# Two layers: linear attention with routed experts, then softmax attention with experts

A Trainium2 kernel in Tile, and a series of changes to it. Each change is traced through the code, then its result is given.

The kernel keeps 4096 tokens as eight SBUF tiles `xs[g]` of 512 tokens and runs two layers over them. In the `l0` block each group is normalised and routed, `place()` scatters the token rows into the DRAM tile `x_sorted` by expert, and `expert_tile(m)` loads 256 rows with one expert's weights and stores the result through `ysr[m]` into `y_sorted`. `combine(g)` then gathers four rows per token by `slots` and adds them, weighted by `wks`, into `xs[g]`. The `l1` block runs softmax attention and the second expert layer per group from its own pools. Most dependencies recorded for each tile, including the DRAM tiles, become semaphore waits (two TensorE instructions get queue order only), and a tile's slot is released when every instruction that accesses it is done.

## The inputs

The reference program's inputs, by name, type and shape:

~~~text
L0_attn_x: float32 [16, 256, 256]
L0_attn_w_qkv: float32 [768, 256]
L0_attn_w_swiglu: float32 [2048, 256]
L0_attn_w_out: float32 [256, 1024]
L0_ffn_gate_w: float32 [256, 32]
L0_ffn_e_bias: float32 [32]
L0_ffn_Wu: float32 [32, 256, 128]
L0_ffn_Wd: float32 [32, 128, 256]
L0_ffn_Wsu: float32 [256, 512]
L0_ffn_Wsd: float32 [512, 256]
L1_attn_Wq_w: float32 [256, 256]
L1_attn_Wq_b: float32 [256]
L1_attn_Wo_w: float32 [256, 256]
L1_attn_Wo_b: float32 [256]
L1_attn_rms_w: float32 [256]
L1_ffn_gate_w: float32 [8, 256]
L1_ffn_gate_b: float32 [8]
L1_ffn_w1: bfloat16 [8, 176, 256]
L1_ffn_w2: bfloat16 [8, 256, 176]
L1_ffn_w3: bfloat16 [8, 176, 256]
L1_ffn_sw1: bfloat16 [176, 256]
L1_ffn_sw2: bfloat16 [256, 176]
L1_ffn_sw3: bfloat16 [176, 256]
~~~

## The kernel

This version passes the check below.

~~~python
from contextlib import ExitStack
import concourse.bass as bass
import concourse.tile as tile
from concourse import mybir
from concourse._compat import with_exitstack
F32 = mybir.dt.float32
I32 = mybir.dt.int32
BF16 = mybir.dt.bfloat16
U32 = mybir.dt.uint32
AF = mybir.ActivationFunctionType
ALU = mybir.AluOpType
AX = mybir.AxisListType
PSUM = bass.MemoryType.PSUM
P = 128
D = 256
KC = D // P
B, S = 16, 256
T = B * S
GT = 512
NG = T // GT
TT = GT // P
F0 = 1024
NF0 = F0 // P
E0, I0 = 32, 128
NGR, TOPG, TOPK0 = 4, 2, 4
SI = 512
NSI = SI // P
H, DK = 16, 16
E1, I1, TOPK1 = 8, 176, 2
F1 = (E1 + 1) * I1
NF1 = -(-F1 // P)
ET = 256
ES = ET // P
MT = (T * TOPK0 + E0 * (ET - 1)) // ET
LN_EPS = 1e-5
RMS_EPS = 1.1920929e-07
NEG = -1e30
C_ID, C_TRI, C_ONE, C_MASK = 0, 128, 256, 384
C_COS, C_SIN, C_EO, C_LT, C_IOTA = 640, 672, 704, 706, 722
C_ROW = 754
C_END = 755
def constants():
    import numpy as np
    c = np.zeros((P, C_END), np.float32)
    r = np.arange(P)
    c[:, C_ID : C_ID + P] = np.eye(P)
    c[:, C_TRI : C_TRI + P] = r[:, None] <= r[None, :]
    c[:, C_ONE : C_ONE + P] = 1.0
    c[:, C_MASK + P : C_MASK + 2 * P] = np.where(r[None, :] <= r[:, None], 0.0, NEG)
    f = np.float32
    inv = f(1.0) / np.power(f(10000.0), np.arange(0, DK, 2, dtype=f) / f(DK))
    ang = np.arange(S, dtype=f)[:, None] * inv[None, :]
    cos, sin = np.cos(ang).astype(f), np.sin(ang).astype(f)
    both = np.concatenate([cos, cos], 1).reshape(2, P, DK)
    turn = np.concatenate([-sin, sin], 1).reshape(2, P, DK)
    c[:, C_COS : C_COS + 32] = both.transpose(1, 0, 2).reshape(P, 32)
    c[:, C_SIN : C_SIN + 32] = turn.transpose(1, 0, 2).reshape(P, 32)
    c[:, C_EO] = 0.25 * ((r // DK) % 2 == 0)
    c[:, C_EO + 1] = 0.25 * ((r // DK) % 2 == 1)
    i = np.arange(NGR)
    c[:, C_LT : C_LT + 16] = (i[None, :] < i[:, None]).reshape(1, 16)
    c[:, C_IOTA : C_IOTA + 32] = np.arange(32)
    c[:, C_ROW] = r
    sel = np.zeros((E1 + 1, NF1 * P), np.float32)
    sel[np.arange(F1) // I1, np.arange(F1)] = 1.0
    return c, sel
@with_exitstack
def two_layers(
    ctx: ExitStack,
    tc: tile.TileContext,
    x, w_qkv, w_sw, w_out, gate0, e_bias, wud, wsu, wsd,
    wq, bq, wo, bo, rms_w, gate1, gate_b, w1, w2, w3,
    consts, esel, out,
):
    nc = tc.nc
    xg = x.rearrange("(g t p) d -> g p t d", p=P, t=TT)
    og = out.rearrange("(g t p) d -> g p t d", p=P, t=TT)
    def kc_rows(ap):
        return ap.rearrange("(k p) n -> p k n", p=P)
    const = ctx.enter_context(tc.tile_pool(name="const", bufs=1))
    xpool = ctx.enter_context(tc.tile_pool(name="xres", bufs=1))
    wres = ctx.enter_context(tc.tile_pool(name="wres", bufs=1))
    cst = const.tile([P, C_END], F32, name="cst")
    nc.sync.dma_start(cst, consts)
    xs = [xpool.tile([P, TT, D], F32, tag=f"x{g}", name=f"x{g}") for g in range(NG)]
    nc.sync.dma_start(xs[0], xg[0])
    ident = cst[:, C_ID : C_ID + P]
    tri = cst[:, C_TRI : C_TRI + P]
    ones = cst[:, C_ONE : C_ONE + P]
    mask = cst[:, C_MASK : C_MASK + 2 * P]
    wqkvsu_t = wres.tile([P, KC, 3 * D + SI], F32, tag="wA", name="wqkvsu")
    nc.sync.dma_start(wqkvsu_t[:, :, : 3 * D], kc_rows(w_qkv))
    g0_t = const.tile([P, KC, E0], F32, name="g0")
    nc.sync.dma_start(g0_t, kc_rows(gate0))
    eb_t = const.tile([P, E0], F32, name="eb")
    nc.sync.dma_start(eb_t, e_bias.partition_broadcast(P))
    wsw_t = wres.tile([P, KC, 2 * F0], F32, tag="wB", name="wsw")
    nc.sync.dma_start(wsw_t, kc_rows(w_sw))
    nc.sync.dma_start(wqkvsu_t[:, :, 3 * D :], kc_rows(wsu))
    wdn_t = wres.tile([P, NF0 + NSI, D], F32, tag="wC", name="wdn")
    nc.sync.dma_start(wdn_t[:, :NF0, :], kc_rows(w_out))
    nc.sync.dma_start(wdn_t[:, NF0:, :], kc_rows(wsd))
    tri_b = const.tile([P, P], BF16, name="tri_b")
    nc.vector.tensor_copy(tri_b, tri)
    ones_b = const.tile([P, P], BF16, name="ones_b")
    nc.vector.tensor_copy(ones_b, ones)
    def rsqrt(pool, v, n, tag):
        y = pool.tile([P, n], F32, tag=f"{tag}y", name=f"{tag}y")
        t = pool.tile([P, n], F32, tag=f"{tag}t", name=f"{tag}t")
        yi = y.bitcast(I32)
        nc.vector.tensor_scalar(yi, v.bitcast(I32), 1, None, ALU.arith_shift_right)
        nc.vector.tensor_scalar(yi, yi, -1.0, float(0x5F3759DF), ALU.mult, ALU.add)
        for _ in range(4):
            nc.vector.tensor_tensor(t, y, y, ALU.mult)
            nc.vector.scalar_tensor_tensor(t, t, -0.5, v, ALU.mult, ALU.mult)
            nc.vector.scalar_tensor_tensor(y, t, 1.5, y, ALU.add, ALU.mult)
        return y
    def norms(work, ps, xt, xnT, keep=None):
        st = work.tile([P, TT, 6], F32, tag="st", name="st")
        mv = work.tile([P, TT, 2], F32, tag="mv", name="mv")
        for t in range(TT):
            nc.vector.bn_stats(st[:, t, :], xt[:, t, :])
            nc.vector.bn_aggr(mv[:, t, :], st[:, t, :])
        var = work.tile([P, TT], F32, tag="var", name="var")
        nc.vector.tensor_scalar(var, mv[:, :, 1], LN_EPS, None, ALU.add)
        rstd = rsqrt(work, var, TT, "ln")
        ssq = work.tile([P, TT], F32, tag="ssq", name="ssq")
        xns = []
        for t in range(TT):
            xn = keep[:, t, :] if keep is not None else work.tile([P, D], F32, tag="xn", name="xn")
            nc.vector.tensor_scalar(
                xn, xt[:, t, :], mv[:, t, 0:1], rstd[:, t : t + 1], ALU.subtract, ALU.mult
            )
            junk = work.tile([P, D], F32, tag="junk", name="junk")
            nc.scalar.activation(junk, xn, AF.Square, accum_out=ssq[:, t : t + 1])
            nc.gpsimd.tensor_tensor(xt[:, t, :], xt[:, t, :], xn, ALU.add)
            xns.append(xn)
        for k in range(KC):
            tp = ps.tile([P, TT, P], F32, tag="a", name="tp")
            for t in range(TT):
                nc.tensor.transpose(tp[:, t, :], xns[t][:, k * P : (k + 1) * P], ident)
            flat = tp.rearrange("p t n -> p (t n)")
            if k % 2:
                nc.scalar.copy(xnT[:, k, :], flat)
            else:
                nc.vector.tensor_copy(xnT[:, k, :], flat)
        ms = work.tile([P, TT], F32, tag="ms", name="ms")
        nc.vector.tensor_scalar(ms, ssq, 1.0 / D, RMS_EPS, ALU.mult, ALU.add)
        return rsqrt(work, ms, TT, "rms")
    def matmul_k(ps_ap, lhs, rhs):
        for k in range(KC):
            nc.tensor.matmul(ps_ap, lhsT=lhs(k), rhs=rhs(k), start=(k == 0), stop=(k == KC - 1))
    def one_hot(work, fi, n, k, tag):
        oh = work.tile([P, TT * k, n], F32, tag=f"{tag}oh", name=f"{tag}oh", bufs=1)
        nc.vector.tensor_tensor(
            oh,
            cst[:, C_IOTA : C_IOTA + n].unsqueeze(1).to_broadcast([P, TT * k, n]),
            fi.unsqueeze(2).to_broadcast([P, TT * k, n]),
            ALU.is_equal,
        )
        return oh
    def chosen(work, key, n, k, tag, fi=None):
        m8 = work.tile([P, TT, 8], F32, tag=f"{tag}m8", name=f"{tag}m8")
        i8 = work.tile([P, TT, 8], U32, tag=f"{tag}i8", name=f"{tag}i8")
        for t in range(TT):
            nc.vector.max(m8[:, t, :], key[:, t, :])
            nc.vector.max_index(i8[:, t, :], m8[:, t, :], key[:, t, :])
        if fi is None:
            fi = work.tile([P, TT * k], F32, tag=f"{tag}fi", name=f"{tag}fi")
        nc.vector.tensor_copy(fi.rearrange("p (t k) -> p t k", k=k), i8[:, :, :k])
        oh = one_hot(work, fi, n, k, tag)
        sel = work.tile([P, TT, n], F32, tag=f"{tag}sel", name=f"{tag}sel")
        nc.vector.tensor_reduce(
            sel, oh.rearrange("p (t k) n -> p t n k", k=k), AX.X, ALU.add
        )
        return sel, oh
    def add_back(work, ps, oT, xt, dst, bias=None):
        sbs = []
        for k in range(KC):
            sb = work.tile([P, GT], F32, tag="h", name="osb", bufs=4)
            if bias is not None:
                nc.scalar.activation(sb, oT[k], AF.Identity, bias=bias[:, k : k + 1])
            elif k % 2:
                nc.scalar.copy(sb, oT[k])
            else:
                nc.vector.tensor_copy(sb, oT[k])
            sbs.append(sb)
        for j in range(TT // 2):
            tp = ps.tile([P, 2, D], F32, tag="a", name="tpo")
            for t in range(2):
                for k in range(KC):
                    c = (2 * j + t) * P
                    nc.tensor.transpose(
                        tp[:, t, k * P : (k + 1) * P], sbs[k][:, c : c + P], ident
                    )
            s = slice(2 * j, 2 * j + 2)
            nc.vector.tensor_tensor(dst[:, s, :], xt[:, s, :], tp, ALU.add)
    dram = ctx.enter_context(tc.tile_pool(name="dram", bufs=1, space=bass.MemoryType.DRAM))
    y_sorted = dram.tile([MT * ET, D], F32, name="y_sorted")
    wks = const.tile([P, NG * TT * TOPK0], F32, name="wks")
    slots = const.tile([P, NG * TT * TOPK0], U32, name="slots")
    def combine(g):
        n = TT * TOPK0
        for t in range(TT):
            for k in range(TOPK0):
                c = g * n + t * TOPK0 + k
                y = const.tile([P, D], F32, tag="yk", name="yk", bufs=4)
                nc.gpsimd.indirect_dma_start(
                    out=y,
                    out_offset=None,
                    in_=y_sorted,
                    in_offset=bass.IndirectOffsetOnAxis(ap=slots[:, c : c + 1], axis=0),
                )
                xt = xs[g][:, t, :]
                nc.vector.scalar_tensor_tensor(xt, y, wks[:, c : c + 1], xt, ALU.mult, ALU.add)
    with ExitStack() as l0:
        keep = l0.enter_context(tc.tile_pool(name="keep", bufs=1))
        work = l0.enter_context(tc.tile_pool(name="work0", bufs=2))
        ps = l0.enter_context(tc.tile_pool(name="ps0", bufs=4, space=PSUM))
        for g in range(1, NG):
            nc.sync.dma_start(xs[g], xg[g])
        xns = [keep.tile([P, TT, D], F32, tag=f"xn{g}", name=f"xn{g}") for g in range(NG)]
        xnTs = {}
        firsts = keep.tile([P, NG * TT * TOPK0], F32, name="firsts")
        ranks = keep.tile([P, NG * TT, E0], F32, name="ranks")
        count = keep.tile([P, E0], BF16, name="count")
        nc.vector.memset(count, 0.0)
        eid = keep.tile([1, P], I32, name="eid")
        x_sorted = dram.tile([MT * ET, D], F32, name="x_sorted")
        xsr = x_sorted.rearrange("(m s p) d -> m p s d", p=P, s=ES)
        ysr = y_sorted.rearrange("(m s p) d -> m p s d", p=P, s=ES)
        zero = const.tile([P, D], F32, tag="yk", name="zero", bufs=4)
        nc.gpsimd.memset(zero, 0.0)
        FILL = 10 * ES
        zeros = x_sorted.rearrange("(r p) d -> p r d", p=P)
        for m in range(0, MT * ES, FILL):
            n = min(FILL, MT * ES - m)
            nc.sync.dma_start(zeros[:, m : m + n, :], zero.unsqueeze(1).to_broadcast([P, n, D]))
        wudr = wud.rearrange("(e p) n -> e p n", p=P)
        def route0(g, xnT):
            lg = ps.tile([P, TT, E0], F32, tag="a", name="lg")
            for t in range(TT):
                matmul_k(
                    lg[:, t, :], lambda k: xnT[:, k, t * P : (t + 1) * P], lambda k: g0_t[:, k, :]
                )
            sc = work.tile([P, TT, E0], F32, tag="sc", name="sc")
            nc.scalar.activation(sc, lg, AF.Exp, scale=-1.0)
            nc.vector.tensor_scalar(sc, sc, 1.0, None, ALU.add)
            nc.vector.reciprocal(sc, sc)
            sfc = work.tile([P, TT, E0], F32, tag="sfc", name="sfc", bufs=1)
            nc.vector.tensor_tensor(
                sfc, sc, eb_t.unsqueeze(1).to_broadcast([P, TT, E0]), ALU.add
            )
            g8 = work.tile([P, TT * NGR, 8], F32, tag="g8", name="g8", bufs=1)
            grp = sfc.rearrange("p t (g e) -> p (t g) e", g=NGR)
            for i in range(TT * NGR):
                nc.vector.max(g8[:, i, :], grp[:, i, :])
            gs = work.tile([P, TT, NGR], F32, tag="gs", name="gs", bufs=1)
            nc.vector.tensor_tensor(
                gs.rearrange("p t g -> p (t g)"), g8[:, :, 0], g8[:, :, 1], ALU.add
            )
            four = [P, TT, NGR, NGR]
            rival = gs.unsqueeze(2).to_broadcast(four)
            own = gs.unsqueeze(3).to_broadcast(four)
            ge = work.tile(four, F32, tag="ge", name="ge", bufs=1)
            gt = work.tile(four, F32, tag="gt", name="gt", bufs=1)
            nc.vector.tensor_tensor(ge, rival, own, ALU.is_ge)
            nc.vector.tensor_tensor(gt, rival, own, ALU.is_gt)
            lt = cst[:, C_LT : C_LT + 16].unsqueeze(1).to_broadcast([P, TT, 16])
            gef, gtf = (a.rearrange("p t i j -> p t (i j)") for a in (ge, gt))
            nc.vector.tensor_tensor(gef, gef, lt, ALU.mult)
            nc.vector.tensor_tensor(gtf, gtf, gef, ALU.max)
            rank = work.tile([P, TT * NGR], F32, tag="rank", name="rank", bufs=1)
            nc.vector.tensor_reduce(
                rank, gt.rearrange("p t i j -> p (t i) j"), AX.X, ALU.add
            )
            nc.vector.tensor_scalar(rank, rank, TOPG - 0.5, None, ALU.is_lt)
            nc.vector.tensor_tensor(
                grp, grp, rank.unsqueeze(2).to_broadcast([P, TT * NGR, 8]), ALU.mult
            )
            nc.vector.tensor_scalar(sfc, sfc, 0.0, None, ALU.add)
            n = TT * TOPK0
            sel, oh = chosen(work, sfc, E0, TOPK0, "r0", firsts[:, g * n : (g + 1) * n])
            oh4 = oh.rearrange("p (t k) n -> p t k n", k=TOPK0)
            nc.vector.tensor_tensor(
                oh4,
                oh4,
                sc.unsqueeze(2).to_broadcast([P, TT, TOPK0, E0]),
                ALU.mult,
            )
            wk = wks[:, g * n : (g + 1) * n]
            nc.vector.tensor_reduce(wk, oh, AX.X, ALU.add)
            wk3 = wk.rearrange("p (t k) -> p t k", k=TOPK0)
            ws = work.tile([P, TT], F32, tag="ws", name="ws")
            nc.vector.tensor_reduce(ws, wk3, AX.X, ALU.add)
            nc.vector.tensor_scalar(ws, ws, 1e-20, None, ALU.add)
            nc.vector.reciprocal(ws, ws)
            nc.vector.tensor_scalar(ws, ws, 2.5, None, ALU.mult)
            nc.vector.tensor_tensor(
                wk3, wk3, ws.unsqueeze(2).to_broadcast([P, TT, TOPK0]), ALU.mult
            )
            selb = work.tile([P, TT, E0], BF16, tag="selb", name="selb")
            nc.vector.tensor_copy(selb, sel)
            rk = ps.tile([P, TT, E0], F32, tag="a", name="rk")
            for t in range(TT):
                nc.tensor.matmul(rk[:, t, :], lhsT=tri_b, rhs=selb[:, t, :], start=True, stop=False)
                nc.tensor.matmul(rk[:, t, :], lhsT=ones_b, rhs=count, start=False, stop=True)
                nc.vector.tensor_tensor(count, count, selb[:, t, :], ALU.add)
            nc.scalar.copy(ranks[:, g * TT : (g + 1) * TT, :], rk)
        def place():
            tot = ps.tile([P, E0], F32, tag="a", name="tot")
            nc.tensor.matmul(tot, lhsT=ones_b, rhs=count, start=True, stop=True)
            ni = work.tile([P, E0], I32, tag="ni", name="ni")
            nc.vector.tensor_scalar(ni, tot, float(ET - 1), None, ALU.add)
            nc.vector.tensor_scalar(ni, ni, ET.bit_length() - 1, None, ALU.arith_shift_right)
            tiles = work.tile([P, E0], F32, tag="tiles", name="tiles", bufs=1)
            nc.vector.tensor_copy(tiles, ni)
            end = tiles
            step = 1
            while step < E0:
                nxt = work.tile([P, E0], F32, tag="end", name="end")
                nc.vector.tensor_copy(nxt[:, :step], end[:, :step])
                nc.vector.tensor_tensor(
                    nxt[:, step:], end[:, step:], end[:, : E0 - step], ALU.add
                )
                end = nxt
                step *= 2
            base = work.tile([P, E0], F32, tag="base", name="base", bufs=1)
            nc.vector.tensor_tensor(base, end, tiles, ALU.subtract)
            nc.vector.tensor_scalar(base, base, float(ET), -1.0, ALU.mult, ALU.add)
            past = work.tile([P, E0], F32, tag="past", name="past", bufs=1)
            nc.vector.tensor_scalar(
                past, end, cst[:, C_ROW : C_ROW + 1], None, ALU.is_le
            )
            ecol = work.tile([P, 1], F32, tag="ecol", name="ecol", bufs=1)
            nc.vector.tensor_reduce(ecol, past, AX.X, ALU.add)
            nc.vector.tensor_scalar(ecol, ecol, float(E0 - 1), None, ALU.min)
            erow = ps.tile([1, P], F32, tag="a", name="erow")
            nc.tensor.matmul(erow, lhsT=ecol, rhs=ident, start=True, stop=True)
            nc.vector.tensor_copy(eid, erow)
            n = TT * TOPK0
            for g in range(NG):
                oh = one_hot(work, firsts[:, g * n : (g + 1) * n], E0, TOPK0, "r0")
                at = work.tile([P, TT, E0], F32, tag="at", name="at")
                nc.vector.tensor_tensor(
                    at,
                    ranks[:, g * TT : (g + 1) * TT, :],
                    base.unsqueeze(1).to_broadcast([P, TT, E0]),
                    ALU.add,
                )
                oh4 = oh.rearrange("p (t k) n -> p t k n", k=TOPK0)
                nc.vector.tensor_tensor(
                    oh4,
                    oh4,
                    at.unsqueeze(2).to_broadcast([P, TT, TOPK0, E0]),
                    ALU.mult,
                )
                row = work.tile([P, TT * TOPK0], F32, tag="row", name="row")
                nc.vector.tensor_reduce(row, oh, AX.X, ALU.add)
                nc.vector.tensor_copy(slots[:, g * n : (g + 1) * n], row)
                for t in range(TT):
                    for k in range(TOPK0):
                        c = g * n + t * TOPK0 + k
                        ins = nc.gpsimd.indirect_dma_start(
                            out=x_sorted,
                            out_offset=bass.IndirectOffsetOnAxis(ap=slots[:, c : c + 1], axis=0),
                            in_=xns[g][:, t, :],
                            in_offset=None,
                        ).ins
                        if scattered:
                            tc.declare_no_dep(ins, group="rows", reason="rows are distinct")
                        tc.add_to_no_dep_group("rows", ins)
                        scattered.append(ins)
        scattered, loads = [], []
        def prep0(g):
            xnTs[g] = keep.tile([P, KC, GT], F32, tag="xnT", name="xnT", bufs=5)
            rs = norms(work, ps, xs[g], xnTs[g], keep=xns[g])
            route0(g, xnTs[g])
            return rs
        def mix0(g, rs):
            xnT = xnTs[g]
            yT = work.tile([P, KC, GT], F32, tag="yT", name="yT", bufs=1)
            for b in range(GT // S):
                wcs, e1s = [], []
                for j in range(2):
                    t = 2 * b + j
                    r = rs[:, t : t + 1]
                    lhs = lambda k, t=t: xnT[:, k, t * P : (t + 1) * P]
                    qk = ps.tile([P, 2, D], F32, tag="a", name="qk")
                    matmul_k(
                        qk.rearrange("p a d -> p (a d)"), lhs, lambda k: wqkvsu_t[:, k, : 2 * D]
                    )
                    v = ps.tile([P, D], F32, tag="d", name="v", bufs=2)
                    matmul_k(v, lhs, lambda k: wqkvsu_t[:, k, 2 * D : 3 * D])
                    ssq = work.tile([P, 2], F32, tag="ssq2", name="ssq2")
                    for a in range(2):
                        junk = work.tile([P, D], F32, tag="junk", name="junk2")
                        nc.scalar.activation(
                            junk, qk[:, a, :], AF.Square, scale=r, accum_out=ssq[:, a : a + 1]
                        )
                    ms = work.tile([P, 2], F32, tag="ms2", name="ms2")
                    nc.vector.tensor_scalar(ms, ssq, 1.0 / D, RMS_EPS, ALU.mult, ALU.add)
                    rr = rsqrt(work, ms, 2, "qk")
                    nq = work.tile([P, 1], F32, tag="nq", name="nq")
                    nk = work.tile([P, 1], F32, tag="nk", name="nk")
                    nc.vector.scalar_tensor_tensor(nq, rr[:, 0:1], -1.0, r, ALU.mult, ALU.mult)
                    nc.vector.tensor_tensor(nk, rr[:, 1:2], r, ALU.mult)
                    e1 = work.tile([P, D], F32, tag="e1", name="e1")
                    nc.scalar.activation(e1, qk[:, 0, :], AF.Exp, scale=nq)
                    nc.gpsimd.tensor_scalar(e1, e1, 1.0, None, ALU.add)
                    wc = work.tile([P, 2, D], F32, tag="wc", name="wc", bufs=2)
                    nc.scalar.activation(wc[:, 1, :], qk[:, 1, :], AF.Exp, scale=nk)
                    nc.vector.scalar_tensor_tensor(
                        wc[:, 0, :], v, r, wc[:, 1, :], ALU.mult, ALU.mult
                    )
                    wcs.append(wc.rearrange("p a d -> p (a d)"))
                    e1s.append(e1)
                ys = []
                for j in range(2):
                    cum = ps.tile([P, 2, D], F32, tag="a", name="cum")
                    cumf = cum.rearrange("p a d -> p (a d)")
                    for i in range(j + 1):
                        nc.tensor.matmul(
                            cumf,
                            lhsT=tri if i == j else ones,
                            rhs=wcs[i],
                            start=(i == 0),
                            stop=(i == j),
                        )
                    den = work.tile([P, D], F32, tag="den", name="den", bufs=1)
                    nc.vector.scalar_tensor_tensor(
                        den, cum[:, 1, :], 1e-6, e1s[j], ALU.add, ALU.mult
                    )
                    nc.vector.reciprocal(den, den)
                    y = work.tile([P, D], F32, tag="y", name="y")
                    nc.vector.tensor_tensor(y, cum[:, 0, :], den, ALU.mult)
                    ys.append(y)
                tp = ps.tile([P, KC, S], F32, tag="a", name="tpy")
                for j in range(2):
                    for k in range(KC):
                        nc.tensor.transpose(
                            tp[:, k, j * P : (j + 1) * P], ys[j][:, k * P : (k + 1) * P], ident
                        )
                nc.scalar.copy(yT[:, :, b * S : (b + 1) * S], tp)
            return yT
        def dense0(g, xnT, yT):
            oT = [ps.tile([P, GT], F32, tag=f"o{k}", name=f"o{k}", bufs=1) for k in range(KC)]
            def down(c, h):
                for k in range(KC):
                    nc.tensor.matmul(
                        oT[k],
                        lhsT=wdn_t[:, c, k * P : (k + 1) * P],
                        rhs=h,
                        start=(c == 0),
                        stop=(c == NF0 + NSI - 1),
                    )
            for f in range(NF0):
                u = ps.tile([P, GT], F32, tag="a", name="u")
                gg = ps.tile([P, GT], F32, tag="a", name="gg")
                matmul_k(
                    gg,
                    lambda k: wsw_t[:, k, F0 + f * P : F0 + (f + 1) * P],
                    lambda k: yT[:, k, :],
                )
                matmul_k(u, lambda k: wsw_t[:, k, f * P : (f + 1) * P], lambda k: yT[:, k, :])
                sg = work.tile([P, GT], F32, tag="s", name="sg", bufs=2)
                nc.scalar.activation(sg, gg, AF.Silu)
                h = work.tile([P, GT], F32, tag="h", name="h", bufs=4)
                nc.vector.tensor_tensor(h, sg, u, ALU.mult)
                down(f, h)
            for f in range(NSI):
                u = ps.tile([P, GT], F32, tag="a", name="su")
                c = 3 * D + f * P
                matmul_k(u, lambda k: wqkvsu_t[:, k, c : c + P], lambda k: xnT[:, k, :])
                down(NF0 + f, relu2(u))
            add_back(work, ps, oT, xs[g], xs[g])
        def relu2(u):
            r = work.tile([P, GT], F32, tag="s", name="r", bufs=2)
            nc.scalar.activation(r, u, AF.Relu)
            a = work.tile([P, GT], F32, tag="h", name="a", bufs=4)
            nc.scalar.activation(a, r, AF.Square)
            return a
        def expert_tile(m):
            xr = work.tile([P, ES, D], F32, tag="xr", name="xr", bufs=2)
            load = nc.sync.dma_start(xr, xsr[m]).ins
            for ins in scattered if m == 0 else []:
                tc.add_manual_dep(
                    load,
                    ins.name,
                    mybir.DependencyInfo(mybir.DependencyClass.Sync, mybir.DependencyReason.DATA),
                    reason="the rows have landed",
                )
            w = work.tile([P, 2 * I0 + D], F32, tag="w", name="w", bufs=2)
            with tc.issue_after(loads[-1] if loads else load):
                v = nc.sync.value_load(eid[0:1, m : m + 1], min_val=0, max_val=E0 - 1)
            loads.append(nc.sync.dma_start(w, wudr[v]).ins)
            tp = ps.tile([P, KC, ET], F32, tag="a", name="tpx")
            for k in range(KC):
                for i in range(ES):
                    nc.tensor.transpose(
                        tp[:, k, i * P : (i + 1) * P], xr[:, i, k * P : (k + 1) * P], ident
                    )
            xT = work.tile([P, KC, ET], F32, tag="xT", name="xT")
            nc.vector.tensor_copy(xT, tp)
            u = ps.tile([P, ET], F32, tag="d", name="eu", bufs=2)
            matmul_k(u, lambda k: w[:, k * I0 : (k + 1) * I0], lambda k: xT[:, k, :])
            r = work.tile([P, ET], F32, tag="er", name="er")
            nc.scalar.activation(r, u, AF.Relu)
            a = work.tile([P, ET], F32, tag="ea", name="ea")
            nc.gpsimd.tensor_tensor(a, r, r, ALU.mult)
            o = ps.tile([P, ES, D], F32, tag="a", name="ed")
            for i in range(ES):
                nc.tensor.matmul(
                    o[:, i, :],
                    lhsT=a[:, i * P : (i + 1) * P],
                    rhs=w[:, 2 * I0 :],
                    start=True,
                    stop=True,
                )
            y = work.tile([P, ES, D], F32, tag="ey", name="ey")
            nc.scalar.copy(y, o)
            nc.scalar.dma_start(ysr[m], y)
        done, rss = 0, []
        for g in range(NG):
            while len(rss) < min(NG, 2 * g + 3):
                rss.append(prep0(len(rss)))
            if g == 0:
                yT = mix0(0, rss[0])
            if len(rss) == NG and not scattered:
                place()
            dense0(g, xnTs[g], yT)
            if g + 1 < NG:
                yT = mix0(g + 1, rss[g + 1])
            if g >= NG // 2:
                upto = MT * (g - NG // 2 + 1) // (NG - NG // 2)
                while done < upto:
                    expert_tile(done)
                    done += 1
    w1_t = wres.tile([P, KC, F1], F32, tag="wB", name="w1")
    nc.gpsimd.dma_start(w1_t, kc_rows(w1))
    w3_t = wres.tile([P, KC, F1], F32, tag="wC", name="w3")
    nc.gpsimd.dma_start(w3_t, kc_rows(w3))
    w2_t = wres.tile([P, NF1, D], F32, tag="wA", name="w2")
    full = (NF1 - 1) * P
    nc.gpsimd.dma_start(w2_t[:, : NF1 - 1, :], kc_rows(w2[:full, :]))
    nc.gpsimd.dma_start(w2_t[: F1 - full, NF1 - 1, :], w2[full:, :])
    wq_t = const.tile([P, KC, D], F32, name="wq")
    nc.sync.dma_start(wq_t, kc_rows(wq))
    wo_t = const.tile([P, KC, D], F32, name="wo")
    nc.sync.dma_start(wo_t, kc_rows(wo))
    bq_t = const.tile([P, D], F32, name="bq")
    nc.sync.dma_start(bq_t, bq.partition_broadcast(P))
    bo_t = const.tile([P, KC], F32, name="bo")
    nc.sync.dma_start(bo_t, bo)
    rw_t = const.tile([P, KC], F32, name="rw")
    nc.sync.dma_start(rw_t, rms_w)
    g1_t = const.tile([P, KC, E1], F32, name="g1")
    nc.sync.dma_start(g1_t, kc_rows(gate1))
    gb_t = const.tile([P, E1], F32, name="gb")
    nc.sync.dma_start(gb_t, gate_b.partition_broadcast(P))
    es_t = const.tile([E1 + 1, NF1 * P], F32, name="es")
    nc.sync.dma_start(es_t, esel)
    for k in range(KC):
        nc.vector.tensor_scalar(
            wq_t[:, k, :], wq_t[:, k, :], rw_t[:, k : k + 1], None, ALU.mult
        )
    with ExitStack() as l1:
        work = l1.enter_context(tc.tile_pool(name="work1", bufs=2))
        ps = l1.enter_context(tc.tile_pool(name="ps1", bufs=3, space=PSUM))
        def route1(xnT):
            lg = ps.tile([P, TT, E1], F32, tag="a", name="lg1")
            for t in range(TT):
                matmul_k(
                    lg[:, t, :], lambda k: xnT[:, k, t * P : (t + 1) * P], lambda k: g1_t[:, k, :]
                )
            n = [P, TT, E1]
            def small(tag):
                return work.tile(n, F32, tag=tag, name=tag)
            e, u, d, l, q = (small(f"sp{i}") for i in range(5))
            nc.scalar.activation(e, lg, AF.Abs)
            nc.scalar.activation(e, e, AF.Exp, scale=-1.0)
            nc.vector.tensor_scalar(u, e, 1.0, None, ALU.add)
            nc.vector.tensor_scalar(d, u, -1.0, None, ALU.add)
            nc.vector.tensor_scalar(q, d, 0.0, None, ALU.is_equal)
            nc.scalar.activation(l, u, AF.Ln)
            nc.vector.tensor_tensor(l, l, q, ALU.add)
            nc.vector.tensor_tensor(d, d, q, ALU.add)
            nc.vector.reciprocal(d, d)
            nc.vector.tensor_tensor(l, l, d, ALU.mult)
            nc.vector.tensor_tensor(l, l, e, ALU.mult)
            sp = small("sp")
            nc.vector.scalar_tensor_tensor(sp, lg, 0.0, l, ALU.max, ALU.add)
            pos = small("pos")
            nc.vector.tensor_scalar(pos, sp, 1e-37, None, ALU.max)
            y = rsqrt(work, pos.rearrange("p t e -> p (t e)"), TT * E1, "sq")
            nc.vector.tensor_tensor(sp, sp, y.rearrange("p (t e) -> p t e", e=E1), ALU.mult)
            key = small("key")
            nc.vector.tensor_tensor(key, sp, gb_t.unsqueeze(1).to_broadcast(n), ALU.add)
            sel, _ = chosen(work, key, E1, TOPK1, "r1")
            cw = work.tile([P, TT, E1 + 1], F32, tag="cw", name="cw")
            nc.vector.memset(cw, 1.0)
            nc.vector.tensor_tensor(cw[:, :, :E1], sel, sp, ALU.mult)
            tp = ps.tile([E1 + 1, GT], F32, tag="a", name="tpc")
            for t in range(TT):
                nc.tensor.matmul(
                    tp[:, t * P : (t + 1) * P], lhsT=cw[:, t, :], rhs=ident, start=True, stop=True
                )
            cwT = work.tile([E1 + 1, GT], F32, tag="cwT", name="cwT")
            nc.vector.tensor_copy(cwT, tp)
            return cwT
        def attend(b, xnT, rs, oT):
            qv = work.tile([P, 2, D], F32, tag="qv", name="qv")
            qr = work.tile([P, 2, D], F32, tag="qr", name="qr")
            tmp = work.tile([P, 2, D], F32, tag="tmp", name="tmp")
            pq = ps.tile([P, 2, D], F32, tag="a", name="pq")
            for j in range(2):
                t = 2 * b + j
                matmul_k(
                    pq[:, j, :], lambda k: xnT[:, k, t * P : (t + 1) * P], lambda k: wq_t[:, k, :]
                )
                nc.vector.scalar_tensor_tensor(
                    qv[:, j, :], pq[:, j, :], rs[:, t : t + 1], bq_t, ALU.mult, ALU.add
                )
                v3, r3, t3 = (a[:, j, :].rearrange("p (h d) -> p h d", d=DK) for a in (qv, qr, tmp))
                hd = DK // 2
                cos = cst[:, C_COS + j * DK : C_COS + (j + 1) * DK].unsqueeze(1)
                sin = cst[:, C_SIN + j * DK : C_SIN + (j + 1) * DK].unsqueeze(1)
                nc.gpsimd.tensor_tensor(r3, v3, cos.to_broadcast([P, H, DK]), ALU.mult)
                half = [P, H, hd]
                nc.gpsimd.tensor_tensor(
                    t3[:, :, :hd], v3[:, :, hd:], sin[:, :, :hd].to_broadcast(half), ALU.mult
                )
                nc.gpsimd.tensor_tensor(
                    t3[:, :, hd:], v3[:, :, :hd], sin[:, :, hd:].to_broadcast(half), ALU.mult
                )
                nc.gpsimd.tensor_tensor(r3, r3, t3, ALU.add)
            tp = ps.tile([P, KC, S], F32, tag="a", name="tpq")
            for j in range(2):
                for c in range(KC):
                    nc.tensor.transpose(
                        tp[:, c, j * P : (j + 1) * P], qr[:, j, c * P : (c + 1) * P], ident
                    )
            kT = work.tile([P, KC, S], F32, tag="kT", name="kT")
            nc.scalar.copy(kT, tp)
            qT = []
            for par in range(2):
                a = work.tile([P, KC, S], F32, tag=f"qT{par}", name=f"qT{par}")
                nc.vector.tensor_scalar(
                    a, tp, cst[:, C_EO + par : C_EO + par + 1], None, ALU.mult
                )
                qT.append(a)
            sums = work.tile([P, 2, H], F32, tag="sums", name="sums")
            po = ps.tile([P, 2, D], F32, tag="d", name="po", bufs=1)
            def scores(i, r, heads, dst):
                n = (i + 1) * P
                nh = len(heads)
                sp = ps.tile([P, nh, n], F32, tag="a", name="sp")
                rows = slice(32 * r, 32 * r + 32)
                for s, (c, par) in enumerate(heads):
                    nc.tensor.matmul(
                        sp[:, s, :],
                        lhsT=qT[par][rows, c, i * P : (i + 1) * P],
                        rhs=kT[rows, c, :n],
                        start=True,
                        stop=True,
                    )
                m = mask[:, 2 * P - n :].unsqueeze(1).to_broadcast([P, nh, n])
                nc.vector.tensor_tensor(dst, sp, m, ALU.add)
                nm = work.tile([P, 4], F32, tag="nm", name="nm", bufs=4)
                nc.vector.tensor_reduce(nm[:, :nh], dst, AX.X, ALU.max, negate=True)
                for s, (c, par) in enumerate(heads):
                    h = c * 8 + 2 * r + par
                    nc.scalar.activation(
                        dst[:, s, :],
                        dst[:, s, :],
                        AF.Exp,
                        bias=nm[:, s : s + 1],
                        accum_out=sums[:, i, h : h + 1],
                    )
            def flip(src, which):
                tp = ps.tile([P, 4, P], F32, tag="a", name="tpp")
                for s in range(4):
                    nc.tensor.transpose(tp[:, s, :], src[:, s, :], ident)
                sb = work.tile([P, 4, P], F32, tag="pT", name="pT", bufs=4)
                if which:
                    nc.scalar.copy(sb, tp)
                else:
                    nc.vector.tensor_copy(sb, tp)
                return sb
            for r in range(4):
                heads = [(c, par) for c in range(KC) for par in range(2)]
                s0 = work.tile([P, 4, P], F32, tag="sc", name="s0", bufs=4)
                scores(0, r, heads, s0)
                p0 = flip(s0, True)
                for s, (c, par) in enumerate(heads):
                    h = (c * 8 + 2 * r + par) * DK
                    nc.tensor.matmul(
                        po[:, 0, h : h + DK],
                        lhsT=p0[:, s, :],
                        rhs=qv[:, 0, h : h + DK],
                        start=True,
                        stop=True,
                    )
                for c in range(KC):
                    s1 = work.tile([P, 2, S], F32, tag="sc", name="s1", bufs=4)
                    scores(1, r, [(c, 0), (c, 1)], s1)
                    p1 = flip(s1.rearrange("p a (b n) -> p (a b) n", b=2), c == 0)
                    for par in range(2):
                        h = (c * 8 + 2 * r + par) * DK
                        for j in range(2):
                            nc.tensor.matmul(
                                po[:, 1, h : h + DK],
                                lhsT=p1[:, 2 * par + j, :],
                                rhs=qv[:, j, h : h + DK],
                                start=(j == 0),
                                stop=(j == 1),
                            )
            nc.vector.reciprocal(sums, sums)
            o = work.tile([P, 2, D], F32, tag="o", name="o")
            nc.vector.tensor_tensor(
                o.rearrange("p a (h d) -> p (a h) d", d=DK),
                po.rearrange("p a (h d) -> p (a h) d", d=DK),
                sums.rearrange("p a h -> p (a h)").unsqueeze(2).to_broadcast([P, 2 * H, DK]),
                ALU.mult,
            )
            tp = ps.tile([P, KC, S], F32, tag="a", name="tpo2")
            for j in range(2):
                for c in range(KC):
                    nc.tensor.transpose(
                        tp[:, c, j * P : (j + 1) * P], o[:, j, c * P : (c + 1) * P], ident
                    )
            nc.scalar.copy(oT[:, :, b * S : (b + 1) * S], tp)
        def mix1(g):
            xnT = work.tile([P, KC, GT], F32, tag="xnT", name="xnT1")
            rs = norms(work, ps, xs[g], xnT)
            cwT = route1(xnT)
            aT = work.tile([P, KC, GT], F32, tag="aT", name="aT")
            for b in range(GT // S):
                attend(b, xnT, rs, aT)
            return xnT, cwT, aT
        def experts1(g, xnT, cwT, aT):
            oT = [ps.tile([P, GT], F32, tag=f"o{k}", name=f"p{k}", bufs=1) for k in range(KC)]
            for c in range(NF1):
                n = min(P, F1 - c * P)
                h1 = ps.tile([P, GT], F32, tag="f", name="h1", bufs=2)
                h3 = ps.tile([P, GT], F32, tag="f", name="h3", bufs=2)
                matmul_k(
                    h1[:n], lambda k: w1_t[:, k, c * P : c * P + n], lambda k: xnT[:, k, :]
                )
                matmul_k(
                    h3[:n], lambda k: w3_t[:, k, c * P : c * P + n], lambda k: xnT[:, k, :]
                )
                cb = ps.tile([P, GT], F32, tag="f", name="cb", bufs=2)
                nc.tensor.matmul(
                    cb[:n], lhsT=es_t[:, c * P : c * P + n], rhs=cwT, start=True, stop=True
                )
                s = work.tile([P, GT], F32, tag="s", name="s1", bufs=3)
                nc.scalar.activation(s[:n], h1[:n], AF.Silu)
                h = work.tile([P, GT], F32, tag="h", name="h1s", bufs=4)
                nc.vector.tensor_tensor(h[:n], s[:n], h3[:n], ALU.mult)
                nc.vector.tensor_tensor(h[:n], h[:n], cb[:n], ALU.mult)
                for k in range(KC):
                    nc.tensor.matmul(
                        oT[k],
                        lhsT=w2_t[:n, c, k * P : (k + 1) * P],
                        rhs=h[:n],
                        start=(c == 0),
                        stop=False,
                    )
            for k in range(KC):
                for c in range(KC):
                    nc.tensor.matmul(
                        oT[k],
                        lhsT=wo_t[:, c, k * P : (k + 1) * P],
                        rhs=aT[:, c, :],
                        start=False,
                        stop=(c == KC - 1),
                    )
            res = work.tile([P, TT, D], F32, tag="res", name="res")
            add_back(work, ps, oT, xs[g], res, bias=bo_t)
            nc.sync.dma_start(og[g], res)
        combine(0)
        nxt = mix1(0)
        for g in range(NG):
            cur = nxt
            if g + 1 < NG:
                combine(g + 1)
                nxt = mix1(g + 1)
            experts1(g, *cur)
def kernel(**inputs):
    import concourse.bacc as bacc
    import numpy as np
    from concourse.bass_utils import run_bass_kernel_spmd
    a = {k: np.asarray(v) for k, v in inputs.items()}
    c, sel = constants()
    w2 = np.concatenate(
        [a["L1_ffn_w2"].transpose(0, 2, 1).reshape(E1 * I1, D), a["L1_ffn_sw2"].T], 0
    )
    def up(w, sw):
        return np.concatenate([a[w].reshape(E1 * I1, D), a[sw]], 0).T
    arrays = {
        "x": a["L0_attn_x"].reshape(T, D),
        "w_qkv": a["L0_attn_w_qkv"].T,
        "w_sw": a["L0_attn_w_swiglu"].T,
        "w_out": a["L0_attn_w_out"].T,
        "gate0": a["L0_ffn_gate_w"],
        "e_bias": a["L0_ffn_e_bias"],
        "wud": np.concatenate(
            [
                a["L0_ffn_Wu"].reshape(E0, KC, P, I0).transpose(0, 2, 1, 3).reshape(E0, P, KC * I0),
                a["L0_ffn_Wd"],
            ],
            2,
        ).reshape(E0 * P, KC * I0 + D),
        "wsu": a["L0_ffn_Wsu"],
        "wsd": a["L0_ffn_Wsd"],
        "wq": a["L1_attn_Wq_w"].T,
        "bq": a["L1_attn_Wq_b"],
        "wo": a["L1_attn_Wo_w"].T,
        "bo": a["L1_attn_Wo_b"].reshape(KC, P).T,
        "rms_w": a["L1_attn_rms_w"].reshape(KC, P).T,
        "gate1": a["L1_ffn_gate_w"].T,
        "gate_b": a["L1_ffn_gate_b"],
        "w1": up("L1_ffn_w1", "L1_ffn_sw1"),
        "w2": w2,
        "w3": up("L1_ffn_w3", "L1_ffn_sw3"),
        "consts": c,
        "esel": sel,
    }
    nc = bacc.Bacc("TRN2", target_bir_lowering=False, num_devices=1)
    sent, args = {}, []
    for name, v in arrays.items():
        v = np.ascontiguousarray(v)
        sent[f"in_{name}"] = v
        args.append(
            nc.dram_tensor(f"in_{name}", v.shape, mybir.dt.from_np(v.dtype), kind="ExternalInput").ap()
        )
    args.append(nc.dram_tensor("out", (T, D), F32, kind="ExternalOutput").ap())
    with tile.TileContext(nc) as tc:
        two_layers(tc, *args)
    r = run_bass_kernel_spmd(nc, [sent], core_ids=[0])
    return r.results[0]["out"].reshape(B, S, D)
~~~

## The check

Each version is built for the chip and then run in the instruction-level simulator with its race detector on. The run must end, and the outputs must be finite and agree with the reference within bounds. A version can fail by a data race (a PSUM bank conflict among them), a semaphore race, a deadlock, NaN or inf, wrong values, a read of memory that it has not written, or a refusal by the build. The simulator fills memory that was never written with NaN and refuses most reads of bytes that still belong to an earlier tile. Tile gives a tile its slot at its first write; tiles of one tag take their slots in the order in which the code first writes them, while other ready work may be reordered; a deadlock over slots is found when the kernel is built.

## Change 1, to the kernel above

~~~diff
--- before.py
+++ after.py
@@ -519,7 +519,23 @@
                 )
             y = work.tile([P, ES, D], F32, tag="ey", name="ey")
             nc.scalar.copy(y, o)
-            nc.scalar.dma_start(ysr[m], y)
+            nc.sync.dma_start(ysr[m], y)
+        def combine(g):
+            n = TT * TOPK0
+            for t in range(TT):
+                for k in range(TOPK0):
+                    c = g * n + t * TOPK0 + k
+                    y = work.tile([P, D], F32, tag="yk", name="yk", bufs=4)
+                    nc.gpsimd.indirect_dma_start(
+                        out=y,
+                        out_offset=None,
+                        in_=y_sorted,
+                        in_offset=bass.IndirectOffsetOnAxis(ap=slots[:, c : c + 1], axis=0),
+                    )
+                    xt = xs[g][:, t, :]
+                    nc.vector.scalar_tensor_tensor(
+                        xt, y, wks[:, c : c + 1], xt, ALU.mult, ALU.add
+                    )
         done, rss = 0, []
         for g in range(NG):
             while len(rss) < min(NG, 2 * g + 3):
~~~

The change issues the `ysr[m]` store from the sync queue rather than the scalar queue, and redefines `combine` inside the `l0` block with its `yk` tile drawn from `work`. Two things are to be checked: whether `work` names an open pool with room for `yk` at every `combine` call, and whether each sync-queue store follows `nc.scalar.copy(y, o)` and lands before the gathers read `y_sorted`.

A `with` statement opens no Python scope, so the inner `def combine(g):` rebinds the name, and `work` is looked up at each call. The calls are `combine(0)` and `combine(g + 1)`, both after `work = l1.enter_context(tc.tile_pool(name="work1", bufs=2))`. So `yk` comes from the open `work1`: its other tiles take 94.94 KiB per partition and four `yk` slots 4 KiB. With 93.88 KiB for `const`, `xres` and `wres` the sum is 192.8 KiB, inside the roughly 208 KiB that the Trainium skill's page "SBUF — State Buffer" gives.

`nc.scalar.copy(y, o)` writes `y` and `nc.sync.dma_start(ysr[m], y)` reads it, a read-after-write that puts a semaphore wait in front of the store on the sync queue. What the copy needs from the sync queue, such as the `xr` and `w` loads of its own `m` and the earlier store that frees its `ey` slot, stands before this store in the code, so the wait can be met. All 95 stores write `y_sorted`, which each gather names whole by `in_=y_sorted`; the gather therefore waits for their completion, and reads landed rows.

Verdict: it passes the check.

Result: the version passed the check.

## Change 2, on top of change 1

~~~diff
--- before.py
+++ after.py
@@ -195,41 +195,27 @@
                     )
             s = slice(2 * j, 2 * j + 2)
             nc.vector.tensor_tensor(dst[:, s, :], xt[:, s, :], tp, ALU.add)
-    dram = ctx.enter_context(tc.tile_pool(name="dram", bufs=1, space=bass.MemoryType.DRAM))
-    y_sorted = dram.tile([MT * ET, D], F32, name="y_sorted")
-    wks = const.tile([P, NG * TT * TOPK0], F32, name="wks")
-    slots = const.tile([P, NG * TT * TOPK0], U32, name="slots")
-    def combine(g):
-        n = TT * TOPK0
-        for t in range(TT):
-            for k in range(TOPK0):
-                c = g * n + t * TOPK0 + k
-                y = const.tile([P, D], F32, tag="yk", name="yk", bufs=4)
-                nc.gpsimd.indirect_dma_start(
-                    out=y,
-                    out_offset=None,
-                    in_=y_sorted,
-                    in_offset=bass.IndirectOffsetOnAxis(ap=slots[:, c : c + 1], axis=0),
-                )
-                xt = xs[g][:, t, :]
-                nc.vector.scalar_tensor_tensor(xt, y, wks[:, c : c + 1], xt, ALU.mult, ALU.add)
     with ExitStack() as l0:
         keep = l0.enter_context(tc.tile_pool(name="keep", bufs=1))
         work = l0.enter_context(tc.tile_pool(name="work0", bufs=2))
         ps = l0.enter_context(tc.tile_pool(name="ps0", bufs=4, space=PSUM))
+        dram = l0.enter_context(tc.tile_pool(name="dram", bufs=1, space=bass.MemoryType.DRAM))
         for g in range(1, NG):
             nc.sync.dma_start(xs[g], xg[g])
         xns = [keep.tile([P, TT, D], F32, tag=f"xn{g}", name=f"xn{g}") for g in range(NG)]
         xnTs = {}
         firsts = keep.tile([P, NG * TT * TOPK0], F32, name="firsts")
         ranks = keep.tile([P, NG * TT, E0], F32, name="ranks")
+        wks = keep.tile([P, NG * TT * TOPK0], F32, name="wks")
+        slots = keep.tile([P, NG * TT * TOPK0], U32, name="slots")
         count = keep.tile([P, E0], BF16, name="count")
         nc.vector.memset(count, 0.0)
         eid = keep.tile([1, P], I32, name="eid")
         x_sorted = dram.tile([MT * ET, D], F32, name="x_sorted")
+        y_sorted = dram.tile([MT * ET, D], F32, name="y_sorted")
         xsr = x_sorted.rearrange("(m s p) d -> m p s d", p=P, s=ES)
         ysr = y_sorted.rearrange("(m s p) d -> m p s d", p=P, s=ES)
-        zero = const.tile([P, D], F32, tag="yk", name="zero", bufs=4)
+        zero = keep.tile([P, D], F32, name="zero")
         nc.gpsimd.memset(zero, 0.0)
         FILL = 10 * ES
         zeros = x_sorted.rearrange("(r p) d -> p r d", p=P)
@@ -525,7 +511,7 @@
             for t in range(TT):
                 for k in range(TOPK0):
                     c = g * n + t * TOPK0 + k
-                    y = work.tile([P, D], F32, tag="yk", name="yk", bufs=4)
+                    y = work.tile([P, D], F32, tag="yk", name="yk", bufs=3)
                     nc.gpsimd.indirect_dma_start(
                         out=y,
                         out_offset=None,
@@ -552,6 +538,8 @@
                 while done < upto:
                     expert_tile(done)
                     done += 1
+        for g in range(NG):
+            combine(g)
     w1_t = wres.tile([P, KC, F1], F32, tag="wB", name="w1")
     nc.gpsimd.dma_start(w1_t, kc_rows(w1))
     w3_t = wres.tile([P, KC, F1], F32, tag="wC", name="w3")
@@ -795,12 +783,10 @@
             res = work.tile([P, TT, D], F32, tag="res", name="res")
             add_back(work, ps, oT, xs[g], res, bias=bo_t)
             nc.sync.dma_start(og[g], res)
-        combine(0)
         nxt = mix1(0)
         for g in range(NG):
             cur = nxt
             if g + 1 < NG:
-                combine(g + 1)
                 nxt = mix1(g + 1)
             experts1(g, *cur)
 def kernel(**inputs):
~~~

The change moves `y_sorted`, `wks`, `slots` and the `dram` pool into the `l0` block, takes `zero` from `const` to `keep`, gives `yk` three buffers, and calls `combine` for all groups before that block closes. Two things are to be checked: whether every gather of `y_sorted` waits for all `ysr` stores and for the `add_back` into `xs[g]`, and whether `keep` and `work0` fit in SBUF with the added tiles.

`upto` takes the values 23, 47, 71 and 95 for `g` from 4 to 7, so all 95 `ysr[m]` stores and all eight `dense0` calls precede the new loop in the code. Each gather reads `in_=y_sorted`, the tile those stores write, and is held until they complete. `add_back(work, ps, oT, xs[g], xs[g])` writes `xs[g]`; the `scalar_tensor_tensor` reads and rewrites it, so it is ordered behind. Eight calls of 16 gathers serve every group once. Of the first layer's results the second layer reads only `xs`, so `slots`, `wks` and `y_sorted` have their last access inside `l0`.

`const` loses four `yk` slots of 1024 bytes and 512 each for `wks` and `slots`: 5120 bytes. `keep` gains 512, 512 and 1024 for `zero`. At these calls `work` is `work0`, which gains three slots, 3072 bytes. The net is zero: 15.5 + 32 + 41.375 + 59.06 + 59.78 = 207.72 KiB per partition, the same total that the version it starts from occupies in this block. Both pools fit.

Verdict: it passes the check.

Result: the version passed the check.

## Change 3, on top of change 1

~~~diff
--- before.py
+++ after.py
@@ -525,7 +525,7 @@
             for t in range(TT):
                 for k in range(TOPK0):
                     c = g * n + t * TOPK0 + k
-                    y = work.tile([P, D], F32, tag="yk", name="yk", bufs=4)
+                    y = work.tile([P, D], F32, tag="yk", name="yk", bufs=3)
                     nc.gpsimd.indirect_dma_start(
                         out=y,
                         out_offset=None,
~~~

The change lowers the buffer count of the `yk` tile in the inner `combine` from four to three. Two things are to be checked: whether each gather into a reused `yk` slot waits for the `scalar_tensor_tensor` that reads the tile three allocations earlier, and whether that instruction can always run to release its slot without waiting on a later gather.

At every call `work` is `work1`, and the 128 gathers write their `yk` tiles in code order through three slots. Tile n takes its slot at its first write, the gather itself, and tile n−3 gives that slot up only when its accessors are done. These are its own gather and `xt, y, wks[:, c : c + 1], xt, ALU.mult, ALU.add`, so the new gather is held until that read has finished. Each gather fills all 128 rows of 256 values, and the reader sees no bytes of an older tile.

The reading instruction waits for its own gather, for `wks`, written in the first layer, and for earlier writers of the same `xt`: `norms`, `add_back` and the preceding term of the sum. All of these stand earlier in the code than gather n. `combine(g + 1)` touches `xs[g + 1]`, while `experts1` of the current group reads `xs[g]`, so no reader hangs on that work either. With one slot free, gather n and then its reader can run; the chain advances through all 128 tiles.

Verdict: it passes the check.

Result: the version passed the check.
